# A change to a kernel

A Trainium2 kernel in Tile. Each change is traced through the code before it is run; then its result is given, and at the end why.

## The inputs

The reference program's inputs, by name, type and shape:

~~~text
x: float32 [8, 128, 36, 36]
L0_conv_c0: float32 [1, 128, 1, 1]
L0_conv_w_x: float32 [128, 128, 1, 1]
L0_conv_b_x: float32 [128]
L0_conv_w_qx: float32 [128, 128, 3, 3]
L0_conv_w_qc: float32 [128, 128, 3, 3]
L0_conv_w_kx: float32 [128, 128, 3, 3]
L0_conv_w_kc: float32 [128, 128, 3, 3]
L0_conv_w_vx: float32 [128, 128, 3, 3]
L0_conv_w_vc: float32 [128, 128, 3, 3]
L0_conv_w_z: float32 [128, 256, 1, 1]
L0_conv_b_z: float32 [128]
L0_conv_w_n: float32 [128, 256, 1, 1]
L0_conv_b_n: float32 [128]
L0_conv_w_h: float32 [128, 384, 1, 1]
L0_conv_b_h: float32 [128]
L0_conv_w_o: float32 [128, 128, 1, 1]
L0_conv_b_o: float32 [128]
L1_attn_mask: bool [4, 512]
L1_attn_Wq: float32 [128, 128]
L1_attn_bq: float32 [128]
L1_attn_Wk: float32 [128, 128]
L1_attn_bk: float32 [128]
L1_attn_w: float32 [128]
L1_attn_bw: float32 [1]
L1_ffn_gate_w: float32 [64, 128]
L1_ffn_gate_b: float32 [64]
L1_ffn_weight1: float32 [64, 129, 512]
L1_ffn_weight2: float32 [64, 513, 128]
~~~

## The kernel

This version passes the check below. Parts that the changes do not touch are left out, as marked.

~~~python
# ... lines 1 to 5 stand in the diff
from concourse.masks import make_identity
from concourse._compat import with_exitstack
F32 = mybir.dt.float32
AF = mybir.ActivationFunctionType
ALU = mybir.AluOpType
AX = mybir.AxisListType
NB, C, H, W = 8, 128, 36, 36
N = H * W
HV, WV = H - 2, W - 2
HW = W // 2
D = HV * WV
CH = 432
NCH = N // CH
RC = H // NCH
T = 108
NT = N // T
TPC = CH // T
KT = [(j, min(128, N - j)) for j in range(0, N, 128)]
NKT = len(KT)
REM = KT[-1][1]
DT = 116
DTILES = [(o, min(DT, D - o)) for o in range(0, D, DT)]
# ... lines 28 to 30 left out
E, HID, O = 64, 512, 128
NHC = HID // 128
EG = 4
NGR = E // EG
NF = 8
FIVES = 4 * 5 * (NF // 2)
SLOTS = []
for m in range(NF // 2):
    for i in range(2):
        half = (m + i) % 2
        SLOTS.append((m, [slice(64 * half + 32 * h, 64 * half + 32 * h + 32) for h in range(2)]))
# ... lines 42 to 54 stand in the diff
    tc: tile.TileContext,
    x: bass.AP,
    c0: bass.AP,
    w_x: bass.AP,
    b_x: bass.AP,
    w_q: bass.AP,
    w_k: bass.AP,
# ... lines 62 to 80 left out
):
    nc = tc.nc
    mm = nc.tensor.matmul
    ctx.enter_context(tc.manual_schedule())
    const = ctx.enter_context(tc.tile_pool(name="const", bufs=1))
    small = ctx.enter_context(tc.tile_pool(name="small", bufs=3))
    dram = ctx.enter_context(
        tc.tile_pool(name="dram", bufs=1, space=bass.MemoryType.DRAM)
    )
    def loaded(ap, name, pool=const, tag=None):
# ... lines 91 to 97 stand in the diff
    pooled = const.tile([128, E, NB], F32, tag="pooled", name="pooled")
    ident = const.tile([128, 128], F32, tag="ident", name="ident")
    make_identity(nc, ident)
    eod = dram.tile([NB, E, O], F32, tag="eod", name="eod")
    with ExitStack() as loop, ExitStack() as score:
        def pool(name, bufs, stack=loop, side="left", space=bass.MemoryType.SB):
            return stack.enter_context(
                tc.tile_pool(name=name, bufs=bufs, side=side, space=space)
# ... lines 106 to 112 stand in the diff
        kstp = pool("kstp", 3, score, "right")
        qfp = pool("qfp", NF + 1, score, "right")
        lp = pool("lp", 3, score, "right")
        rpp = pool("rpp", 3, score, "right")
        acc = pool("acc", 2, score, "right")
        ps_d = pool("ps_d", 2, score, "right", bass.MemoryType.PSUM)
        ps_n = pool("ps_n", 4, space=bass.MemoryType.PSUM)
        def big_tile(name):
            return big.tile([128, NT * 128], F32, tag="big", name=name)
        def chunk_tile(name):
            return chunks.tile([128, CH], F32, tag="chunk", name=name)
        def aux(name):
            return ps_n.tile([128, 512], F32, tag="n", name=name)
        xs = {}
# ... lines 127 to 147 stand in the diff
        nc.gpsimd.memset(ones, 1.0)
        gavg = const.tile([C, C], F32, tag="gavg", name="gavg")
        gavg3 = gavg.rearrange("p (g r) -> p g r", r=C // G)
        nc.gpsimd.memset(gavg, G / C)
        nc.gpsimd.affine_select(
            out=gavg3, in_=gavg3, compare_op=ALU.is_ge, fill=0.0, base=0,
            pattern=[[-(C // G), G], [0, C // G]], channel_multiplier=1,
        )
        nc.gpsimd.affine_select(
# ... lines 157 to 178 stand in the diff
            ve = small.tile(shape, F32, tag="ve", name="ve")
            nc.vector.tensor_scalar(ve, var, eps, None, ALU.add)
            return ve
        def rsqrt(dst, ve):
# ... lines 183 to 188 stand in the diff
            return (True, rest)
        behind = [0]
        def bmm(out, lhsT, rhs, **kw):
            behind[0] += max(out.free_size(), 128) + 20
            mm(out, lhsT, rhs, **kw)
        def turned_to(out, in_, identity):
            behind[0] += 148
            nc.tensor.transpose(out, in_, identity)
        def conv_turns(taps, rows, y0, dst, inner):
# ... lines 198 to 200 left out
            for j in range(4):
# ... lines 202 to 207 left out
                ps = ps.rearrange("p (a b) -> p a b", b=HW)
                for (t0, cols), used in ((even, j < 3), (odd, j > 0)):
                    if used:
                        d = dst[:, :, cols]
                        m = ps[:, :, t0 : t0 + d.shape[-1]]
                        if j == 0 or (j == 1 and cols is odd[1]):
                            nc.vector.tensor_copy(d, m)
                        elif j == 2 and cols is odd[1]:
                            nc.vector.tensor_sub(d, d, m)
# ... lines 217 to 248 stand in the diff
                nc.vector.bn_stats(st[:, c, :], r[:, c * CH : (c + 1) * CH])
                yield step()
            mv = small.tile([C, 2], F32, tag="gn_mv", name="gn_mv")
            nc.vector.bn_aggr(mv, st)
            yield matmuls(1)
            pm = aux("pm")
            bmm(pm[:, :1], gavg, mv[:, 0:1], start=True, stop=True)
            yield TAKE
            gm = small.tile([C, 1], F32, tag="gm", name="gm")
            nc.vector.tensor_copy(gm, pm[:, :1])
            dev = small.tile([C, 1], F32, tag="dev", name="dev")
            nc.vector.tensor_sub(dev, mv[:, 0:1], gm)
            nc.vector.scalar_tensor_tensor(dev, dev, dev, mv[:, 1:2], ALU.mult, ALU.add)
            yield matmuls(1)
            pv = aux("pgv")
# ... lines 264 to 269 stand in the diff
            wxn = chunk_tile("wxn")[:, :C]
            nc.gpsimd.tensor_scalar(wxn, wx_s, rs, None, ALU.mult)
            yield matmuls(3)
            pb = aux("pb")
            bmm(pb[:, :1], wxn, gm, start=True, stop=True)
            yield TAKE
# ... lines 276 to 278 left out
            for c in range(NCH):
# ... lines 280 to 292 left out
                yield step()
                eng.tensor_sub(u[:, 2], e1, o0)
                eng.tensor_sub(u[:, 3], o1, o0)
                yield matmuls(1)
        convolved = {}
        def grid(t, width):
# ... lines 299 to 304 stand in the diff
                )
        def layer0(b):
            r = xs[b][:, :N]
# ... lines 308 to 316 stand in the diff
                    wv_t, (r0, nr), 1, grid(v[:, r0 * WV : (r0 + nr) * WV], WV), True
                )
            yield matmuls(1)
            vw = big_tile("vw")[:DT, : NDT * C].rearrange("p (j c) -> p j c", c=C)
            for g in range(0, NDT, 4):
                some = DTILES[g : g + 4]
                tp = aux("pvw")
# ... lines 324 to 339 left out
                q = chunk_tile("q0")
# ... lines 341 to 404 left out
        def signs():
            sign = big_tile("sign")[:, : NF * 128]
            nc.gpsimd.memset(sign, 0.0)
            for n, first, half in ((5, 0, sign[:, : NF * 64]), (6, FIVES, sign[:, NF * 64 :])):
                groups = NF * 64 >> n
                for r in range(n):
                    v = half.rearrange("p (g h b l) -> p g h b l", g=groups, b=2, l=2**r)
                    for bit, value in ((0, -1.0), (1, 1.0)):
                        w = v[:, :, :, bit, :]
                        nc.gpsimd.affine_select(
                            out=w, in_=w, compare_op=ALU.not_equal, fill=value, base=-first - r,
                            pattern=[[-n, groups], [0, 2 ** (n - 1 - r)], [0, 2**r]],
# ... lines 417 to 445 stand in the diff
            nc.vector.tensor_copy(cs_s, pcs2[:, :, 0])
            nc.vector.tensor_scalar(fb_s, pcs2[:, :, 1], -SHIFT, None, ALU.add)
# ... lines 448 to 459 stand in the diff
            st = small.tile([128, NKT, 6], F32, tag="ln_st", name="ln_st")
            mv = small.tile([128, NKT, 2], F32, tag="ln_mv", name="ln_mv")
            nc.gpsimd.memset(mv, 1.0)
            yield matmuls(2)
            for g in range(0, NKT, 4):
                tp = aux("tpl")
                some = list(range(g, min(g + 4, NKT)))
# ... lines 467 to 481 left out
            full = N // 128
            nc.sync.dma_start(
                tokd[b][: full * 128].rearrange("(t p) c -> p t c", p=128), tok[:, :full, :]
            )
            o, n = KT[-1]
            nc.sync.dma_start(tokd[b][o : o + n], tok[:n, NKT - 1, :])
# ... lines 488 to 494 stand in the diff
            rs = small.tile([128, NKT], F32, tag="ln_rs", name="ln_rs")
# ... lines 496 to 516 stand in the diff
                tp = aux("tpc")
                some = list(range(g, min(g + 4, NKT)))
                for t in some:
                    o, n = KT[t]
                    turned_to(
                        tp[:, (t - g) * 128 : (t - g) * 128 + n], xh[:n, t, :C], ident[:n, :n]
                    )
                yield TAKE
                lo, hi = KT[g][0], KT[some[-1]][0] + KT[some[-1]][1]
                nc.vector.tensor_copy(xT[:, lo:hi], tp[:, : hi - lo])
                yield matmuls()
            xr = two.tile([128, C + 1], F32, tag="xr", name="xr")
# ... lines 529 to 555 stand in the diff
            bmm(pq[:, :CH], a_q[:, q * 128 : (q + 1) * 128], xT[:, c * CH : (c + 1) * CH],
               start=True, stop=True)
            yield TAKE
            nc.scalar.activation(qf[:, 0, :], pq[:, :CH], AF.Exp, bias=fb_s[:, q : q + 1])
            nc.gpsimd.tensor_scalar(
                qf[:, 1, :], qf[:, 0, :], cs_s[:, q : q + 1], None, ALU.mult
# ... lines 562 to 568 stand in the diff
                t2 = big_tile("t2").rearrange("p (t c) -> p t c", c=128)
                mv = two.tile([T, NT, 2], F32, tag="t2_mv", name="t2_mv")
                attended[b] = (t2, mv)
            t2, mv = attended[b]
# ... lines 573 to 603 stand in the diff
                    t2[:T, at, :], pa[:, :C], inv, t2[:T, at, :], ALU.mult, ALU.add
                )
# ... lines 606 to 622 stand in the diff
        def gate_logits(b, chunks):
            t2, mv = attended[b]
            if b not in logits:
                logits[b] = (
                    big_tile("probs")[:E, :N],
                    small.tile([E, NCH], F32, tag="mx", name="mx"),
                )
            pr, mx = logits[b]
# ... lines 631 to 637 left out
            def turned(c, name):
                tp = aux("tp2")
                for j in range(TPC):
                    turned_to(tp[:, j * T : (j + 1) * T], t2[:T, c * TPC + j, :], ident[:T, :T])
                return tp, chunk_tile(name)
            for c in chunks:
                tp, tt = turned(c, "t2T")
# ... lines 645 to 663 stand in the diff
                nc.vector.tensor_copy(xc, tp[:, :CH])
                yield matmuls(2)
                pg = aux("pg")
                bmm(pg[:E, :CH], gw_s, xc, start=True, stop=True)
                yield TAKE
# ... lines 669 to 673 left out
        def gate_tokens(b):
            t2, _ = attended.pop(b)
            pr, mx = logits.pop(b)
            nm = small.tile([E, 1], F32, tag="nm", name="nm")
            yield step()
            nc.vector.tensor_reduce(nm, mx, AX.X, ALU.max, negate=True)
            yield step(2)
            tot = small.tile([E, 1], F32, tag="tot", name="tot")
            nc.scalar.activation(pr, pr, AF.Exp, bias=nm, accum_out=tot)
            yield step(2)
# ... lines 684 to 691 stand in the diff
            gt = big_tile("gt")[:E, :N]
            nc.vector.match_replace(out=gt, in_to_replace=top, in_values=pr, imm_value=0.0)
            yield step(2)
            (nc.vector if b == NB - 1 else nc.gpsimd).tensor_sub(gt, pr, gt)
            nc.sync.dma_start(gd[b], gt)
            yield matmuls(3)
            half = NT // 2
# ... lines 699 to 719 left out
        def drain(*gens):
            for g in gens:
                for _ in g:
                    pass
        order = list(range(NKT - 1))
        order.insert(5, NKT - 1)
        units = [(b, c, j) for b in range(NB) for c in range(NCH) for j in order]
        slots = []
# ... lines 728 to 743 stand in the diff
            qf = qfp.tile([128, 2, CH], F32, tag="qf", name="qf")
            qf_of[b, c, q] = qf
            return query_block(b, c, q, qf)
        def products(u, k, part, outs):
            b, c, j = units[u]
            kf = kf_of[u]
            if j < NKT - 1:
                q, rows = SLOTS[k]
                for h in range(2):
# ... lines 753 to 781 stand in the diff
            u, k = slots[p]
            lq = lq_of[u, k // 2]
            o = 2 * (k % 2)
            mult = nc.vector.tensor_mul
            rem = units[u][2] == NKT - 1
            if k in DVE_PAIRS and not rem:
                if k == DVE_PAIRS[0]:
                    live["d"] = acc.tile([128, CH], F32, tag="accd", name="accd")
                    mult(live["d"], ns[0], lq[:, o, :])
                    mult(ns[1], ns[1], lq[:, o + 1, :])
                    nc.vector.tensor_add(live["d"], ns[1], live["d"])
                else:
                    for h in range(2):
                        mult(ns[h], ns[h], lq[:, o + h, :])
                    for h in range(2):
# ... lines 797 to 836 stand in the diff
                says = next(self[0], None)
                if says is None:
                    self.popleft()
                self.wants_matmuls, rest = says or (True, 0)
                self.ready = p + rest
            def due(self, p, wants_matmuls):
# ... lines 843 to 876 stand in the diff
            rem = j == NKT - 1
            if k == 0:
                prefetch(u + 2)
                if c == 0 and j == 1:
                    if b > 0:
# ... lines 882 to 891 stand in the diff
            if pending and pending[0][0] <= p:
                exps(p, *pending.popleft()[1:])
            last = p + 1 == len(slots) or slots[p + 1][0] != u
            if j == order[-1] and u + 1 < len(units) and k % 3:
                used = IN_TURN.index(SLOTS[k][0]) + 1
                if used < NF:
# ... lines 898 to 909 stand in the diff
            tc.tile_pool(name="wts", bufs=4, side="right", reuse_waits="tile")
        )
        hidp = ctx.enter_context(tc.tile_pool(name="hidp", bufs=2, side="right"))
        biases = ctx.enter_context(tc.tile_pool(name="biases", bufs=1, side="right"))
        ps_last = ctx.enter_context(
            tc.tile_pool(name="ps_last", bufs=4, side="right", space=bass.MemoryType.PSUM)
        )
        def load_experts(g):
            es = slice(g * EG, (g + 1) * EG)
            w1 = wts.tile([128, EG, HID], F32, tag="w1", name="w1")
            nc.sync.dma_start(w1, weight1[es, :128, :].rearrange("e d h -> d e h"))
            w2 = wts.tile([128, EG, NHC * O], F32, tag="w2", name="w2")
            nc.sync.dma_start(
                w2, weight2[es, :HID, :].rearrange("e (p c) o -> p e (c o)", c=NHC)
            )
# ... lines 925 to 932 stand in the diff
        pooled_s = biases.tile([128, E, 32], F32, tag="pooled_s", name="pooled_s")
        nc.gpsimd.memset(pooled_s, 0.0)
        nc.gpsimd.tensor_copy(pooled_s[:, :, : NB - 1], pooled[:, :, : NB - 1])
        drain(*urgent)
        drain(gate_tokens(NB - 1))
    last = ctx.enter_context(tc.tile_pool(name="last", bufs=1))
    def aux(name):
        return ps_last.tile([128, 512], F32, tag="aux", name=name)
    nc.vector.tensor_copy(pooled_s[:, :, NB - 1], pooled[:, :, NB - 1])
    gates, res = [], []
    for b in range(NB):
        if b % 2 == 0:
            gates.append(last.tile([128, N], F32, tag=f"gates{b}", name="gates"))
        nc.sync.dma_start(gates[b // 2][E * (b % 2) : E * (b % 2) + E], gd[b])
        res.append(big_tile("res")[:, :N])
        nc.sync.dma_start(res[b], t2d[b])
    out_s = last.tile([128, NGR, O], F32, tag="out_s", name="out_s")
    hidden, hidden_t, sums_of = {}, {}, {}
    def inner(g):
        ph = aux("phid")
# ... lines 953 to 961 stand in the diff
    def turned(g):
        x = hidden.pop(g)
        pt = aux("phT")
        for c in range(NHC):
            nc.tensor.transpose(pt[:, c * 128 : (c + 1) * 128], x[:, c::NHC], ident)
# ... lines 967 to 997 left out
        eos.append(last.tile([128, O], F32, tag=f"eo{h}", name="eo"))
# ... lines 999 to 1012 left out
def kernel(**inputs):
# ... lines 1014 to 1025 left out
    weight1, weight2 = a["L1_ffn_weight1"], a["L1_ffn_weight2"]
# ... lines 1027 to 1031 left out
        "w_q": taps(conv["w_qx"]),
        "w_k": taps(conv["w_kx"]),
        "w_v": taps(conv["w_vx"]),
        "w_vc": taps(conv["w_vc"]),
# ... lines 1036 to 1054 left out
    for name, v in laid.items():
        v = _np.ascontiguousarray(v)
        arrays[f"in_{name}_dram"] = v
        args.append(
            nc.dram_tensor(
# ... lines 1060 to 1062 left out
    args.append(nc.dram_tensor("out_0_dram", (NB, C, N), F32, kind="ExternalOutput").ap())
# ... lines 1064 to 1067 left out
~~~

## The check

Each version is built for the chip and then run in the instruction-level simulator with its race detector on. The run must end, and the outputs must be finite and agree with the reference within bounds. A version can fail by a data race, a semaphore race, a deadlock, NaN or inf, wrong values, a read of memory that it has not written, or a refusal by the build. The simulator fills memory that was never written with NaN and refuses most reads of bytes that still belong to an earlier tile. Tile gives a tile its slot at its first write; tiles of one tag take their slots in the order in which the code first writes them, while other ready work may be reordered; a deadlock over slots is found when the kernel is built. The race detector takes semaphore waits and drains, with what follows from them, as order. Queue order serves between TensorE's matmuls and transposes, except in the row-tile case below; on another engine it does not order a compute instruction's write after an earlier compute instruction's read, whatever the distance. It also counts as data races, when nothing orders them, two engines on one PSUM bank and 32-partition quadrant, reads included; two matmuls from different row tiles of one tiling mode into one bank and quadrant; and two Pool instructions in which different Q7 cores both read or both write the same 16 partitions, the cores being counted from each operand's start partition. A wait on an engine's compute instruction covers its earlier compute instructions. Most reads of SBUF or PSUM bytes last written under another tensor's name are refused, padding included.

## Change 1, to the kernel above

~~~diff
--- before.py
+++ after.py
@@ -1,5 +1,6 @@
 from collections import deque
 from contextlib import ExitStack
+from itertools import chain
 import concourse.bass as bass
 import concourse.tile as tile
 from concourse import mybir
@@ -42,13 +43,14 @@
     SLOTS.append((NF // 2 + m, [slice(64 * h, 64 * h + 64) for h in range(2)]))
 NP = len(SLOTS)
 IN_TURN = [m + i for m in range(NF // 2) for i in (0, NF // 2)]
-FIRST = 6
-NES = 9
 LAG = 3
 SHIFT = 6.5
 DVE_PAIRS = (2, 5, 8, 11)
-PACE = 350
-REM_SLOTS = [([q + m for m in range(NF // 2)], rows) for q, rows in SLOTS[:3]]
+PACE = 400
+HALVES = [slice(0, 64), slice(64, 128)]
+REM_BANKS = [[(q + i, rows) for i in range(2) for rows in HALVES] for q in (0, 2)]
+REM_BANKS.append([(NF // 2 + i, slice(0, 128)) for i in range(4)])
+REM_SLOTS = [REM_BANKS[:2], REM_BANKS[2:]]
 @with_exitstack
 def kernel_body(
     ctx: ExitStack,
@@ -91,7 +93,8 @@
         t = pool.tile(list(ap.shape), F32, tag=tag or name, name=name)
         nc.sync.dma_start(t, ap)
         return t
-    kd = [dram.tile([NKT, 128, NF * 128], F32, tag=f"kd{b % 2}", name=f"kd{b}") for b in range(NB)]
+    kd = [dram.tile([128, NF, N], F32, tag=f"kd{b % 2}", name=f"kd{b}") for b in range(NB)]
+    krd = [dram.tile([128, NF, 2 * REM], F32, tag=f"krd{b % 2}", name=f"krd{b}") for b in range(NB)]
     tokd = [dram.tile([N, C], F32, tag=f"tokd{b % 2}", name=f"tokd{b}") for b in range(NB)]
     t2d = [dram.tile([C, N], F32, tag=f"t2d{b}", name=f"t2d{b}") for b in range(NB)]
     gd = [dram.tile([E, N], F32, tag=f"gd{b}", name=f"gd{b}") for b in range(NB)]
@@ -106,7 +109,7 @@
             )
         big = pool("big", 8, ctx)
         chunks = pool("chunks", 8)
-        etp = pool("etp", NES)
+        etp = pool("etp", NKT + 1)
         one = pool("one", 1)
         two = pool("two", 2)
         kfp = pool("kfp", 3, score, "right")
@@ -127,21 +130,34 @@
         def load_x(b):
             xs[b] = big_tile(f"x{b}")
             nc.sync.dma_start(xs[b][:, :N], x[b])
+        raw_taps, turned_taps = {}, {}
+        def load_raw_taps(w, name):
+            h = big_tile(name)[:, : 12 * C].rearrange("p (y j c) -> p y j c", y=3, j=4)
+            g = w.rearrange("i (y x) o -> i y x o", x=3)
+            g1 = chunk_tile("g1")[:, : 3 * C].rearrange("p (y c) -> p y c", y=3)
+            nc.sync.dma_start(h[:, :, 0, :], g[:, :, 0, :])
+            nc.sync.dma_start(h[:, :, 3, :], g[:, :, 2, :])
+            nc.sync.dma_start(g1, g[:, :, 1, :])
+            raw_taps[name] = (h, g1)
         load_x(0)
         wx_s = loaded(w_x, "w_x")
         bx_s = loaded(b_x, "b_x")
+        load_raw_taps(w_k, "wk_t")
+        w_in = [loaded(w, "w_in", chunks, "chunk") for w in (wq1, wk1)]
+        load_raw_taps(w_v, "wv_t")
+        load_raw_taps(w_q, "wq_t")
         wh_s = loaded(w_h, "w_h")
         bh_s = loaded(b_h, "b_h")
         wo_s = loaded(w_o, "w_o")
         bo_s = loaded(b_o, "b_o")
         c0_s = loaded(c0, "c0")
-        gw_s = loaded(gate_w, "gate_w")
-        gb_s = loaded(gate_b, "gate_b")
         w1_s = loaded(w1v, "w1v")
         bq_s = loaded(bq1, "bq1")
         bk_s = loaded(bk1, "bk1")
         bw_s = const.tile([128, 1], F32, tag="bw", name="bw_s")
         nc.sync.dma_start(bw_s, bw.to_broadcast([128, 1]))
+        gw_s = loaded(gate_w, "gate_w")
+        gb_s = loaded(gate_b, "gate_b")
         neg_half = const.tile([128, NT], F32, tag="neg_half", name="neg_half")
         nc.gpsimd.memset(neg_half, -0.5)
         ones = const.tile([128, 128], F32, tag="ones", name="ones")
@@ -157,22 +173,38 @@
             out=gavg3, in_=gavg3, compare_op=ALU.is_ge, fill=0.0, base=C // G - 1,
             pattern=[[C // G, G], [0, C // G]], channel_multiplier=-1,
         )
+        pairs = const.tile([128, 2, 2], F32, tag="pairs", name="pairs")
+        nc.gpsimd.memset(pairs, 0.0)
+        for s in range(2):
+            nc.gpsimd.memset(pairs[64 * s : 64 * s + 64, 1, s : s + 1], 1.0)
+            for o in (32 * s, 64 + 32 * s):
+                nc.gpsimd.memset(pairs[o : o + 32, 0, s : s + 1], 1.0)
+        by_key = const.tile([128, 2, REM], F32, tag="by_key", name="by_key")
+        for s in range(2):
+            nc.vector.tensor_reduce(
+                by_key[:, s, :], ident.rearrange("p (b m) -> p m b", m=REM), AX.X, ALU.add
+            )
         xpad = one.tile([C, H + 2, W + 2], F32, tag="xpad", name="xpad")
         nc.gpsimd.memset(xpad, 0.0)
         xwin = one.tile([C, 4, (H + 2) * HW], F32, tag="xwin", name="xwin")
         for r in (0, H + 1):
             nc.gpsimd.memset(xwin[:, :, r * HW : (r + 1) * HW], 0.0)
-        wvc_s = big_tile("wvc_s")[:, : 9 * C]
-        nc.sync.dma_start(wvc_s, w_vc.rearrange("i t o -> i (t o)"))
-        pv = aux("pv")
-        for t in range(9):
-            mm(pv[:, :1], wvc_s[:, t * C : (t + 1) * C], c0_s, start=(t == 0), stop=(t == 8))
-        vc = small.tile([C, 1], F32, tag="vc", name="vc")
-        nc.vector.tensor_copy(vc, pv[:, :1])
-        ph = aux("ph")
-        mm(ph[:, :1], wh_s[:, 2, :], vc, start=True, stop=True)
         hb = const.tile([C, 1], F32, tag="hb", name="hb")
-        nc.vector.tensor_add(hb, ph[:, :1], bh_s)
+        def context():
+            wvc_s = big_tile("wvc_s")[:, : 9 * C]
+            nc.sync.dma_start(wvc_s, w_vc.rearrange("i t o -> i (t o)"))
+            yield
+            pv = aux("pv")
+            for t in range(9):
+                mm(pv[:, :1], wvc_s[:, t * C : (t + 1) * C], c0_s, start=(t == 0), stop=(t == 8))
+            yield
+            vc = small.tile([C, 1], F32, tag="vc", name="vc")
+            nc.vector.tensor_copy(vc, pv[:, :1])
+            yield
+            ph = aux("ph")
+            mm(ph[:, :1], wh_s[:, 2, :], vc, start=True, stop=True)
+            yield
+            nc.vector.tensor_add(hb, ph[:, :1], bh_s)
         LNEXP = "natural_log_exp_and_others"
         nc.scalar.preload_act_table_set(LNEXP)
         def plus_eps(var, eps, shape):
@@ -183,6 +215,7 @@
             p, f = dst.shape
             nc.gpsimd.tensor_tensor(dst, ve, neg_half[:p, :f], ALU.pow)
         TAKE = (False, 1)
+        ASIDE = (None, 1)
         def step(rest=1):
             return (False, rest)
         def matmuls(rest=0):
@@ -217,32 +250,29 @@
                         else:
                             nc.vector.tensor_add(d, m, d)
                 yield matmuls()
-        turned_taps = {}
-        def load_taps(w, name):
+        def turn_taps(name, eng):
+            h, g1 = raw_taps[name]
+            half = chunk_tile("half")[:, : 3 * C].rearrange("p (y c) -> p y c", y=3)
+            eng.tensor_add(half, h[:, :, 0, :], h[:, :, 3, :])
+            eng.tensor_scalar(half, half, 0.5, None, ALU.mult)
+            eng.tensor_scalar(g1, g1, 0.5, None, ALU.mult)
+            eng.tensor_add(h[:, :, 1, :], half, g1)
+            eng.tensor_sub(h[:, :, 2, :], half, g1)
+            turned_taps[name] = dram.tile([C, 12 * C], F32, tag=name, name=f"{name}_d")
+            nc.sync.dma_start(turned_taps[name], h.rearrange("p y j c -> p (y j c)"))
+        def load_taps(name):
+            if name in raw_taps:
+                return raw_taps.pop(name)[0]
             t = big_tile(name)[:, : 12 * C]
-            h = t.rearrange("p (y j c) -> p y j c", y=3, j=4)
-            if name in turned_taps:
-                nc.sync.dma_start(t, turned_taps[name])
-                return h
-            g = w.rearrange("i (y x) o -> i y x o", x=3)
-            g1 = chunk_tile("g1")[:, : 3 * C].rearrange("p (y c) -> p y c", y=3)
-            nc.sync.dma_start(h[:, :, 0, :], g[:, :, 0, :])
-            nc.sync.dma_start(h[:, :, 3, :], g[:, :, 2, :])
-            nc.sync.dma_start(g1, g[:, :, 1, :])
-            half = chunk_tile("half")[:, : 3 * C].rearrange("p (y c) -> p y c", y=3)
-            nc.vector.tensor_add(half, h[:, :, 0, :], h[:, :, 3, :])
-            nc.vector.tensor_scalar(half, half, 0.5, None, ALU.mult)
-            nc.vector.scalar_tensor_tensor(h[:, :, 1, :], g1, 0.5, half, ALU.mult, ALU.add)
-            nc.vector.scalar_tensor_tensor(h[:, :, 2, :], g1, -0.5, half, ALU.mult, ALU.add)
-            turned_taps[name] = dram.tile([C, 12 * C], F32, tag=name, name=f"{name}_d")
-            nc.sync.dma_start(turned_taps[name], t)
-            return h
+            nc.sync.dma_start(t, turned_taps[name])
+            return t.rearrange("p (y j c) -> p y j c", y=3, j=4)
         taps = {}
         def normal(b):
             if b not in xs:
                 load_x(b)
             r = xs[b][:, :N]
-            taps["k"] = load_taps(w_k, "wk_t")
+            if b > 0:
+                taps["k"] = load_taps("wk_t")
             yield step(4)
             st = small.tile([C, NCH, 6], F32, tag="gn_st", name="gn_st")
             for c in range(NCH):
@@ -264,6 +294,8 @@
             bmm(pv[:, :1], gavg, dev, start=True, stop=True)
             yield TAKE
             ve = plus_eps(pv[:, :1], 1e-5, [C, 1])
+            if b == 0:
+                turn_taps("wk_t", nc.vector)
             yield step(2)
             rs = small.tile([C, 1], F32, tag="gn_rs", name="gn_rs")
             rsqrt(rs, ve)
@@ -299,6 +331,8 @@
             return t.rearrange("p (a b) -> p a b", b=width)
         def conv_keys(b):
             k = convolved["k"] = big_tile("k0")
+            if b == 0:
+                taps["k"] = load_taps("wk_t")
             for r0, nr in KROWS:
                 yield from conv_turns(
                     taps["k"], (r0, nr), 1, grid(k[:, r0 * WV : (r0 + nr) * WV], WV), True
@@ -308,9 +342,9 @@
             k = convolved.pop("k")
             while gates:
                 yield step()
-            wv_t = load_taps(w_v, "wv_t")
+            wv_t = load_taps("wv_t")
             v = big_tile("v0")
-            wq_t = load_taps(w_q, "wq_t")
+            wq_t = load_taps("wq_t")
             yield matmuls(3)
             for r0, nr in KROWS:
                 yield from conv_turns(
@@ -417,29 +451,31 @@
                             channel_multiplier=1,
                         )
             return sign
+        feat = {}
         def features(sign):
-            feat = []
-            for name, wt in (("a_q", wq1), ("a_k", wk1)):
-                wt_s = chunk_tile("w_in")[:, :C]
-                nc.sync.dma_start(wt_s, wt)
+            for name, wt_s in zip(("a_q", "a_k"), w_in):
                 tp = aux("w_t")
                 nc.tensor.transpose(tp[:, :C], wt_s, ident)
+                yield
                 wT = chunk_tile("wT")[:, :C]
                 nc.vector.tensor_copy(wT, tp[:, :C])
+                yield
                 a = const.tile([C, NF * 128], F32, tag=name, name=name)
                 for o in range(0, NF * 128, 512):
                     pa = aux("pa")
                     mm(pa, wT, sign[:, o : o + 512], start=True, stop=True)
+                    yield
                     nc.vector.tensor_copy(a[:, o : o + 512], pa)
-                feat.append(a)
-            a_q, a_k = feat
+                feat[name] = a
             wb = small.tile([128, 2], F32, tag="wb", name="wb")
             nc.vector.tensor_copy(wb[:, 0:1], w1_s)
             nc.vector.tensor_add(wb[:, 1:2], bq_s, bk_s)
+            yield
             pcs = aux("pcs")
             for q in range(NF):
                 mm(pcs[:, 2 * q : 2 * q + 2], sign[:, q * 128 : (q + 1) * 128], wb,
                    start=True, stop=True)
+            yield
             cs_s = const.tile([128, NF], F32, tag="cs", name="cs_s")
             fb_s = const.tile([128, NF], F32, tag="fb", name="fb_s")
             pcs2 = pcs[:, : 2 * NF].rearrange("p (q t) -> p q t", t=2)
@@ -448,12 +484,14 @@
             absw = small.tile([128, 1], F32, tag="absw", name="absw")
             nc.vector.tensor_scalar(absw, w1_s, -1.0, None, ALU.mult)
             nc.vector.tensor_tensor(absw, absw, w1_s, ALU.max)
+            yield
             psw = aux("psw")
             mm(psw[:, :1], ones, absw, start=True, stop=True)
+            yield
             eb_s = const.tile([128, 1], F32, tag="eb", name="eb_s")
             nc.vector.tensor_sub(eb_s, bw_s, psw[:, :1])
-            return a_q, a_k, cs_s, fb_s, eb_s
-        prepared, made = {}, set()
+            feat.update(cs_s=cs_s, fb_s=fb_s, eb_s=eb_s)
+        prepared, made, covered = {}, set(), {}
         def tokens(b):
             r = xs.pop(b)
             tok = big_tile("tok")[:, : NKT * C].rearrange("p (t c) -> p t c", c=C)
@@ -488,7 +526,7 @@
             for t, (o, n) in enumerate(KT):
                 nc.vector.bn_stats(st[:n, t, :], tok[:n, t, :])
                 nc.vector.bn_aggr(mv[:n, t, :], st[:n, t, :])
-                if t % 3 == 2:
+                if t % 2 == 1:
                     yield step()
             ve = plus_eps(mv[:, :, 1], 1e-5, [128, NKT])
             yield step(2)
@@ -496,21 +534,14 @@
             rsqrt(rs, ve)
             xh = big_tile("xh")[:, : NKT * (C + 1)].rearrange("p (t c) -> p t c", c=C + 1)
             nc.gpsimd.memset(xh[:, :, C : C + 1], 1.0)
-            yield matmuls()
-            for g in range(0, NKT, 4):
-                tp = aux("tpn")
-                some = list(range(g, min(g + 4, NKT)))
-                for t in some:
-                    o, n = KT[t]
-                    turned_to(tp[:n, (t - g) * C : (t - g + 1) * C], r[:, o : o + n], ident)
-                yield TAKE
-                for t in some:
-                    n = KT[t][1]
-                    nc.vector.tensor_scalar(
-                        xh[:n, t, :C], tp[:n, (t - g) * C : (t - g + 1) * C],
-                        mv[:n, t, 0:1], rs[:n, t : t + 1], ALU.subtract, ALU.mult,
-                    )
-                yield matmuls()
+            yield ASIDE
+            for t, (o, n) in enumerate(KT):
+                nc.gpsimd.tensor_scalar(
+                    xh[:n, t, :C], tok[:n, t, :], mv[:n, t, 0:1], rs[:n, t : t + 1],
+                    ALU.subtract, ALU.mult,
+                )
+                if t % 3 == 2 or t == NKT - 1:
+                    yield ASIDE if t < NKT - 1 else step()
             xT = big_tile("xT")[:, :N]
             yield matmuls(2)
             for g in range(0, NKT, 4):
@@ -529,27 +560,35 @@
             for i in range(TPC):
                 nc.sync.dma_start(xr[32 * i : 32 * i + REM], xh[:REM, NKT - 1, :])
             prepared[b] = (xh, xT, xr)
-        def keys(b, tiles):
+        def keys(b, lo, hi):
             xT = prepared[b][1]
+            n = hi - lo
+            first = b == 0 and lo == 0
+            if first:
+                kf_of[0] = kfp.tile([128, NF, 128], F32, tag="kf", name="kf")
+            if hi == N:
+                kr = one.tile([128, NF, 2, REM], F32, tag="kr", name="kr")
             yield matmuls(1)
-            for t in tiles:
-                o, n = KT[t]
-                for q0 in (0, NF // 2):
-                    some = slice(q0, q0 + NF // 2)
-                    pk = aux("pk1").rearrange("p (q t) -> p q t", t=128)
-                    for q in range(NF // 2):
-                        bmm(pk[:, q, :n], a_k[:, (q0 + q) * 128 : (q0 + q + 1) * 128],
-                           xT[:, o : o + n], start=True, stop=True)
-                    yield TAKE
-                    ks = kstp.tile([128, NF // 2, 128], F32, tag="ks", name="ks")
-                    nc.scalar.activation(ks[:, :, :n], pk[:, :, :n], AF.Exp)
-                    kd3 = kd[b][t].rearrange("p (q t) -> p q t", t=128)[:, some, :]
-                    nc.sync.dma_start(kd3[:, :, :n], ks[:, :, :n])
-                    if n == REM:
-                        nc.sync.dma_start(kd3[:, :, n : 2 * n], ks[:, :, :n])
-                    if q0 > 0:
-                        made.add((b, t))
-                    yield matmuls()
+            for q in range(NF):
+                pk = aux("pk1")[:, :n]
+                bmm(pk, a_k[:, q * 128 : (q + 1) * 128], xT[:, lo:hi], start=True, stop=True)
+                yield TAKE
+                ks = kf_of[0][:, q, :] if first else kstp.tile(
+                    [128, CH], F32, tag="ks", name="ks")[:, :n]
+                nc.scalar.activation(ks, pk, AF.Exp)
+                nc.sync.dma_start(kd[b][:, q, lo:hi], ks)
+                if hi == N:
+                    for x in range(2):
+                        nc.gpsimd.tensor_scalar(
+                            kr[:, q, x, :], ks[:, n - REM :],
+                            pairs[:, q // (NF // 2), x : x + 1], None, ALU.mult,
+                        )
+                yield matmuls()
+            if hi == N:
+                nc.sync.dma_start(krd[b], kr.rearrange("p q x t -> p q (x t)"))
+            done = covered.setdefault(b, set())
+            done.update(range(lo, hi))
+            made.update((b, t) for t, (o, m) in enumerate(KT) if done.issuperset(range(o, o + m)))
         def query_block(b, c, q, qf):
             xT = prepared[b][1]
             pq = aux("pq1")
@@ -562,7 +601,6 @@
             )
             yield matmuls()
         attended = {}
-        whole = set()
         def attend(b, c, es):
             xh, _, xr = prepared[b]
             if c == 0:
@@ -573,31 +611,22 @@
             own = range(c * TPC, (c + 1) * TPC)
             for at in own:
                 nc.sync.dma_start(t2[:T, at, :], tokd[b][at * T : (at + 1) * T])
-            def attended_to(i, some):
-                pa = aux("pa1")[:T, : C + 1]
-                for j in some:
+            for i, at in enumerate(own):
+                sums = two.tile([T, C + 1], F32, tag="sums", name="sums")
+                for some in (range(6), range(6, NKT)):
+                    pa = aux("pa1")[:T, : C + 1]
+                    for j in some:
+                        if j < NKT - 1:
+                            e, v = es[j][:, i * T : (i + 1) * T], xh[:, j, :]
+                        else:
+                            rows = slice(32 * i, 32 * i + REM)
+                            e, v = es[j][rows, :T], xr[rows]
+                        bmm(pa, e, v, start=(j == some[0]), stop=(j == some[-1]))
+                    yield TAKE
                     if j < NKT - 1:
-                        e, v = es[j][:, i * T : (i + 1) * T], xh[:, j, :]
-                    else:
-                        rows = slice(32 * i, 32 * i + REM)
-                        e, v = es[j][rows, :T], xr[rows]
-                    bmm(pa, e, v, start=(j == some[0]), stop=(j == some[-1]))
-                return pa
-            sums = one.tile([T, TPC, C + 1], F32, tag="sums", name="sums")
-            for i in range(TPC):
-                pa = attended_to(i, order[:FIRST])
-                yield TAKE
-                nc.vector.tensor_copy(sums[:, i, :], pa)
-                if i == TPC - 1:
-                    live_es[0] -= FIRST
-                yield matmuls()
-            while len(es) < NKT:
-                yield step()
-            yield matmuls()
-            for i, at in enumerate(own):
-                pa = attended_to(i, order[FIRST:])
-                yield TAKE
-                nc.vector.tensor_add(pa, pa, sums[:, i, :])
+                        nc.vector.tensor_copy(sums, pa)
+                        yield matmuls()
+                nc.vector.tensor_add(pa, pa, sums)
                 inv = small.tile([T, 1], F32, tag="inv", name="inv")
                 nc.vector.reciprocal(inv, pa[:, C : C + 1])
                 nc.vector.scalar_tensor_tensor(
@@ -606,17 +635,12 @@
                 st = small.tile([T, 6], F32, tag="t2_st", name="t2_st")
                 nc.vector.bn_stats(st, t2[:T, at, :])
                 nc.vector.bn_aggr(mv[:, at, :], st)
-                if i == TPC - 1:
-                    live_es[0] -= NKT - FIRST
                 yield matmuls()
             if c == NCH - 1:
                 prepared.pop(b)
-                whole.add(b)
             if b == NB - 1:
                 yield from gate_logits(b, [c])
         def gating(b):
-            while b not in whole:
-                yield step()
             yield from gate_logits(b, range(NCH))
             yield from gate_tokens(b)
         logits = {}
@@ -645,19 +669,16 @@
                 yield TAKE
                 nc.vector.tensor_copy(tt, tp[:, :CH])
                 nc.sync.dma_start(t2d[b][:, c * CH : (c + 1) * CH], tt)
-                yield matmuls(1)
-                tp = aux("tp3")
-                for j in range(TPC):
-                    turned_to(tp[:T, j * C : (j + 1) * C], tt[:, j * T : (j + 1) * T], ident)
-                yield TAKE
-                for j in range(TPC):
-                    t = c * TPC + j
-                    nc.vector.tensor_scalar(
-                        t2[:T, t, :], tp[:T, j * C : (j + 1) * C],
-                        mv[:, t, 0:1], rs[:, t - tiles[0] : t - tiles[0] + 1],
-                        ALU.subtract, ALU.mult,
+                yield matmuls()
+            yield ASIDE
+            for c in chunks:
+                for t in range(c * TPC, (c + 1) * TPC):
+                    (nc.gpsimd if chunks[-1] > chunks[0] or c < NCH - 1 else nc.vector).tensor_scalar(
+                        t2[:T, t, :], t2[:T, t, :], mv[:, t, 0:1],
+                        rs[:, t - tiles[0] : t - tiles[0] + 1], ALU.subtract, ALU.mult,
                     )
-                yield matmuls(1)
+                yield ASIDE if c < chunks[-1] else step()
+            yield matmuls(1)
             for c in chunks:
                 tp, xc = turned(c, "xc")
                 yield TAKE
@@ -684,8 +705,11 @@
             inv = small.tile([E, 1], F32, tag="ginv", name="ginv")
             nc.vector.reciprocal(inv, tot)
             yield step()
-            nc.scalar.activation(pr, pr, AF.Copy, scale=inv)
-            yield step(2)
+            if b == NB - 1:
+                nc.scalar.activation(pr, pr, AF.Copy, scale=inv)
+            else:
+                nc.gpsimd.tensor_scalar(pr, pr, inv, None, ALU.mult)
+            yield step(3)
             top = small.tile([E, 8], F32, tag="top", name="top")
             nc.vector.max(out=top, in_=pr)
             yield step()
@@ -728,16 +752,15 @@
         for u, (b, c, j) in enumerate(units):
             slots += [(u, k) for k in range(len(REM_SLOTS) if j == NKT - 1 else NP)]
         kf_of, qf_of, lq_of, live = {}, {}, {}, {}
-        def ends(u, k):
-            return k % 2 == 1 or (units[u][2] == NKT - 1 and k == len(REM_SLOTS) - 1)
         def prefetch(u):
-            if u < len(units):
+            if u < len(units) and u not in kf_of:
                 b, c, j = units[u]
                 assert (b, j) in made
                 n = 128 if j < NKT - 1 else 32
                 kf = kfp.tile([128, NF, 128], F32, tag="kf", name="kf")
+                o = KT[j][0]
                 nc.sync.dma_start(
-                    kf[:, :, :n], kd[b][j].rearrange("p (q t) -> p q t", t=128)[:, :, :n]
+                    kf[:, :, :n], kd[b][:, :, o : o + n] if j < NKT - 1 else krd[b]
                 )
                 kf_of[u] = kf
         def new_block(b, c, q):
@@ -753,29 +776,29 @@
                     mm(outs[h][:, :CH], kf[rows[h], q, :], qf_of[b, c, q][rows[h], part, :],
                        start=True, stop=True)
                 return
-            blocks, rows = REM_SLOTS[k]
-            for i, q in enumerate(blocks):
-                for h in range(2):
-                    for s in range(TPC):
-                        mm(outs[h][32 * s : 32 * s + 32, i * T : (i + 1) * T], kf[rows[h], q, :32],
-                           qf_of[b, c, q][rows[h], part, s * T : (s + 1) * T],
-                           start=True, stop=True)
+            for out, bank in zip(outs, REM_SLOTS[k]):
+                for i, (q, rows) in enumerate(bank):
+                    mm(out[32 * i : 32 * i + 32, :CH], kf[rows, q, :32],
+                       qf_of[b, c, q][rows, part, :], start=True, stop=True)
+        def banks(u, k):
+            return 2 if units[u][2] < NKT - 1 else len(REM_SLOTS[k])
         def denominators(p):
             if p >= len(slots):
                 return
             u, k = slots[p]
             d = ps_d.tile([128, 2, 512], F32, tag="d", name="d")
-            products(u, k, 0, [d[:, h, :] for h in range(2)])
+            n = banks(u, k)
+            products(u, k, 0, [d[:, h, :] for h in range(n)])
             if k % 2 == 0:
                 lq_of[u, k // 2] = lp.tile([128, 4, CH], F32, tag="lq", name="lq")
             lq = lq_of[u, k // 2]
             o = 2 * (k % 2)
-            nc.scalar.activation(lq[:, o : o + 2, :], d[:, :, :CH], AF.Ln)
-            if ends(u, k):
-                some = lq[:, : o + 2, :]
+            nc.scalar.activation(lq[:, o : o + n, :], d[:, :n, :CH], AF.Ln)
+            if k % 2 == 1:
+                some = lq[:, : o + n, :]
                 nc.scalar.activation(some, some, AF.Exp, scale=-1.0)
         def numerators(p):
-            ns = [ps_n.tile([128, 512], F32, tag="n", name="n") for _ in range(2)]
+            ns = [ps_n.tile([128, 512], F32, tag="n", name="n") for _ in range(banks(*slots[p]))]
             products(*slots[p], 1, ns)
             return [ps[:, :CH] for ps in ns]
         def terms(p, ns):
@@ -797,40 +820,46 @@
                         nc.vector.tensor_add(live["d"], ns[h], live["d"])
             else:
                 rp = rpp.tile([128, 2, CH], F32, tag="rp", name="rp")
-                for h in range(2):
-                    mult(rp[:, h, :], ns[h], lq[:, o + h, :])
-                if k == 0:
+                for h, n in enumerate(ns):
+                    mult(rp[:, h, :], n, lq[:, o + h, :])
+                if rem:
+                    live.setdefault("rem", []).extend(rp[:, h, :] for h in range(len(ns)))
+                elif k == 0:
                     live["r"] = rp
                 elif k == 1:
                     live["p"] = acc.tile([128, 2, CH], F32, tag="accp", name="accp")
                     nc.gpsimd.tensor_add(live["p"], live["r"], rp)
                 else:
                     nc.gpsimd.tensor_add(live["p"], live["p"], rp)
-            if ends(u, k):
+            if k % 2 == 1:
                 lq_of.pop((u, k // 2))
         def sums(u):
             s = live.pop("p")
             nc.gpsimd.tensor_add(s[:, 0, :], s[:, 0, :], s[:, 1, :])
-            if units[u][2] < NKT - 1:
-                d = live.pop("d")
-                nc.gpsimd.tensor_add(d, s[:, 0, :], d)
-                return d
-            d = s[:, 0, :T]
-            nc.gpsimd.tensor_add(s[:, 0, : 2 * T], s[:, 0, : 2 * T], s[:, 0, 2 * T :])
-            nc.gpsimd.tensor_add(d, d, s[:, 0, T : 2 * T])
+            d = live.pop("d")
+            nc.gpsimd.tensor_add(d, s[:, 0, :], d)
             return d
-        es, live_es = {}, [0]
+        es = {}
         def exps(p, u, d):
             b, c, j = units[u]
-            while live_es[0] == NES:
+            while urgent and len(es.get((b, c), ())) == 1:
                 urgent.run(p)
             e = etp.tile([128, CH], F32, tag="e", name="e")
-            live_es[0] += 1
             nc.scalar.activation(e[:, : d.shape[-1]], d, AF.Exp, bias=eb_s)
-            of_chunk = es.setdefault((b, c), {})
-            of_chunk[j] = e
-            if len(of_chunk) == FIRST:
-                urgent.append(attend(b, c, of_chunk))
+            es.setdefault((b, c), {})[j] = e
+            if len(es[b, c]) == NKT:
+                urgent.append(attend(b, c, es.pop((b, c))))
+        def rem_scores(p, u, rps):
+            yield matmuls(1)
+            ps = aux("rem")
+            for h, rp in enumerate(rps):
+                for i in range(TPC):
+                    mm(ps[32 * i : 32 * i + 32, :T], by_key.rearrange("p x m -> p (x m)"),
+                       rp[:, i * T : (i + 1) * T], start=(h == 0), stop=(h == len(rps) - 1))
+            behind[0] += 3 * (T + 20)
+            yield TAKE
+            exps(p + 2, u, ps[:, :T])
+            yield matmuls()
         class Lane(deque):
             wants_matmuls, ready = True, 0
             def run(self, p):
@@ -843,34 +872,45 @@
                 return self and self.wants_matmuls == wants_matmuls and self.ready <= p
         first_of_all, urgent, gates, background = lanes = [Lane() for _ in range(4)]
         balance = [0]
-        def take_turns(p):
+        def take_turns(p, k):
             for lane in lanes:
-                if lane.due(p, False):
+                if k not in DVE_PAIRS or lane is first_of_all:
+                    if lane.due(p, False):
+                        lane.run(p)
+                elif lane.due(p, None):
                     lane.run(p)
-        def matmul_turn(p):
+        def matmul_turn(p, k):
             before = behind[0]
             for lane in lanes:
                 while lane.due(p, True) and behind[0] == before:
-                    if lane is not first_of_all and balance[0] < 0:
+                    paced = balance[0] < 0 or k + 1 in DVE_PAIRS
+                    if lane is not first_of_all and paced or lane is gates and urgent:
                         break
                     lane.run(p)
-            balance[0] = min(balance[0] - (behind[0] - before) + PACE, PACE)
-        load_x(1)
+            balance[0] = min(balance[0] - (behind[0] - before) + PACE, 2 * PACE)
         drain(normal(0))
+        for name in ("wv_t", "wq_t"):
+            turn_taps(name, nc.gpsimd)
         sign = signs()
         drain(conv_keys(0))
-        a_q, a_k, cs_s, fb_s, eb_s = features(sign)
-        drain(layer0(0), tokens(0), keys(0, order[:3]))
+        aside = chain(context(), features(sign))
+        for i, _ in enumerate(layer0(0)):
+            if i > 8:
+                next(aside, None)
+        drain(aside)
+        a_q, a_k, cs_s, fb_s, eb_s = (feat[n] for n in ("a_q", "a_k", "cs_s", "fb_s", "eb_s"))
+        drain(tokens(0), keys(0, 0, 128))
         for i, q in enumerate(IN_TURN):
             if i < 3:
                 drain(new_block(0, 0, q))
             else:
                 first_of_all.append(new_block(0, 0, q))
-        urgent.append(keys(0, order[3:]))
-        for u in range(2):
-            prefetch(u)
         for p in range(LAG):
             denominators(p)
+        drain(keys(0, 128, 512))
+        prefetch(1)
+        for lo, hi in ((512, 896), (N - REM, N), (896, N - REM)):
+            urgent.append(keys(0, lo, hi))
         pending = deque()
         for p, (u, k) in enumerate(slots):
             b, c, j = units[u]
@@ -882,10 +922,10 @@
                         gates.append(gating(b - 1))
                     if b + 1 < NB:
                         background.extend(
-                            (normal(b + 1), conv_keys(b + 1), layer0(b + 1), tokens(b + 1),
-                             keys(b + 1, range(NKT)))
+                            (normal(b + 1), conv_keys(b + 1), layer0(b + 1), tokens(b + 1))
+                            + tuple(keys(b + 1, o, o + CH) for o in range(0, N, CH))
                         )
-            take_turns(p)
+            take_turns(p, k)
             ns = numerators(p)
             denominators(p + LAG)
             terms(p, ns)
@@ -898,12 +938,14 @@
                     first_of_all.append(new_block(*units[u + 1][:2], IN_TURN[used]))
             elif j == order[-2] and last and u + 2 < len(units):
                 first_of_all.append(new_block(*units[u + 2][:2], IN_TURN[0]))
-            matmul_turn(p)
-            if last:
+            matmul_turn(p, k)
+            if last and rem:
+                first_of_all.append(rem_scores(p, u, live.pop("rem")))
+            elif last:
                 pending.append((p + 7, u, sums(u)))
         while pending:
             exps(p, *pending.popleft()[1:])
-        take_turns(len(slots))
+        take_turns(len(slots), 0)
         assert not first_of_all and not gates and not background
         score.close()
         wts = ctx.enter_context(
@@ -925,8 +967,8 @@
             return w1, w2
         urgent.run(len(slots))
         experts = [load_experts(g) for g in range(4)]
-        b1_s = biases.tile([NGR, EG, HID], F32, tag="b1", name="b1_s")
-        nc.sync.dma_start(b1_s, weight1[:, 128, :].rearrange("(g q) h -> g q h", q=EG))
+        b1_s = biases.tile([E, HID], F32, tag="b1", name="b1_s")
+        nc.sync.dma_start(b1_s, weight1[:, 128, :])
         b2_s = biases.tile([128, O], F32, tag="b2", name="b2_s")
         for h in range(2):
             nc.sync.dma_start(b2_s[E * h : E * (h + 1)], weight2[:, HID, :])
@@ -953,9 +995,9 @@
         for q in range(EG):
             mm(ph[32 * q : 32 * q + 32, :], pooled_s[:, g * EG + q, :], experts[g][0][:, q, :],
                start=True, stop=False)
-        of_group = ident[:NGR, g : g + 1].to_broadcast([NGR, 32])
         for q in range(EG):
-            mm(ph[32 * q : 32 * q + 32, :], of_group, b1_s[:, q, :], start=False, stop=True)
+            own = ident[:E, g * EG + q : g * EG + q + 1].to_broadcast([E, 32])
+            mm(ph[32 * q : 32 * q + 32, :], own, b1_s, start=False, stop=True)
         x = hidp.tile([128, HID], F32, tag="hid", name="hid")
         nc.scalar.activation(x, ph, AF.Gelu)
         hidden[g] = x
~~~

### Trace

1. The hunks in order.
- Constants: FIRST and NES go, PACE becomes 400, `REM_BANKS` has three banks, `REM_SLOTS` has two slots.
- DRAM: `kd` is now [128, 8, 1296], `krd` is [128, 8, 32]. `etp` grows from 9 to 12.
- Taps are loaded raw and then turned. `w_in` goes into `chunks`. The gate loads move later.
- `pairs` and `by_key` are new in `const`. `context()` and `features()` become generators.
- `ASIDE`; `xh` is made from `tok` on Pool.
- `keys(b, lo, hi)` with `kr`, `covered` and `made`.
- `attend` uses two PSUM groups per token tile; `gating` loses its wait on `whole`.
- `gate_logits` normalizes `t2` in place; `pr` is scaled on Pool except for the last image.
- `prefetch`, `products`, `denominators`, `terms`, `rem_scores`, `exps`, the turns and the start-up.
- `b1_s` is [64, 512].

2. Does the remainder product compute the right thing? REM = 1296 - 1280 = 16. `REM_BANKS[0]` is (0, 0:64), (0, 64:128), (1, 0:64), (1, 64:128), written to quadrants 0 to 3. Bank 1 holds q = 2 and 3. Bank 2 holds q = 4 to 7 with 128 rows. `pairs[:, 0, s]` is one on 32s.. and 64+32s.., so each 64-row product picks one 32-row group per x. `pairs[:, 1, s]` is one on 64 rows. These are the groups of `SLOTS`. Each bank and quadrant of a bank gets one row tile. Closed by `out[32 * i : 32 * i + 32, :CH]`.

3. Does `by_key` fold correctly? `ident` viewed as `p (b m) -> p m b` with m=16 and reduced gives one where p % 16 == m. Product row 32i + 16x + t has p % 16 == t, so eight rows per key are summed, and three `rp` slices accumulate. Both halves of each 32 output rows carry the keys. `attend` reads `32 * i : 32 * i + REM`. The `start=(h == 0)` matmul clears its own quadrant only, so the four i groups are independent. Closed.

4. Are key tiles made before `prefetch` asserts? Image 0: `keys(0, 0, 128)` fills `kf_of[0]` and (128, 512) covers tiles 1 to 3. Tile 4 is needed at u=2, slot 24. Query blocks take slots 0 to 4 and leave the balance at -260. Slot 5 is paced, slot 6 starts the generator, slot 7 is barred by `k + 1 in DVE_PAIRS`. The eight products land at 8, 9, 11, 12, 14, 15, 17, 18, and `made` grows at 20. The remainder follows at about 21 to 30, needed at slot 36. Tiles 7 to 9 are done at about 30, needed at 62. Closed by these counts.

5. `etp`: eleven tiles of a chunk plus one of the next fill 12. The second `exps` of the next chunk runs `while urgent and len(...) == 1`, so the `attend` reads are written first. Closed.

6. `rpp` has 3 slots. The remainder unit ends at slot 61 with A and B (slots 60, 61) held in `live["rem"]`. `rem_scores` is appended after the matmul turn of 61. Slot 62 takes it to `yield matmuls(1)`, so its matmuls are written in the turn of slot 63. Before that, `terms` wrote C at 62 and D at 63, and C is still held by `live["r"]`. All three slots are occupied at D's first write. Is that a cycle? D waits for the remainder matmuls. On TensorE they stand behind `numerators(63)` and `denominators(66)`. The first has its `ps_n` slots; the second needs a `ps_d` slot freed by an earlier Ln and the third `lp` slot. The remainder's own `n` slot is free, since slot 63 holds two of four. None needs D. No dependency cycle follows, provided the build lets TensorE work pass the blocked DVE write; what `manual_schedule` does is not printed. A residual risk remains.

7. The Pool memsets of `pairs`. `memset(pairs, 0.0)` starts at partition 0. Then for s=0: [0:64], [0:32], [64:96]; for s=1: [64:128], [32:64], [96:128]. The GPSIMD page of the Trainium skill says consecutive Pool instructions are no barrier between the Q7 cores. The check counts cores from each operand's start partition. `pairs[0:64, 1, 0:1]` has cores 2 and 3 write partitions 32-63. `pairs[32:64, 0, 1:2]` has cores 0 and 1 write 32-63.

8. Is that pair ordered? The byte sets are disjoint: offset 8 of each partition against offset 4. Neither reads the other, so no data dependency calls for a wait. Both overlap the zero memset, and a wait on that orders each behind it, not the two against one another. The same holds for `pairs[64:128, 1, 1:2]`, where cores 2 and 3 write 96-127, against `pairs[96:128, 0, 1:2]`, where cores 0 and 1 do.

9. Could neighbours order them? The next printed Pool instruction is `nc.gpsimd.memset(xpad, 0.0)`, starting at 0, so its cores 6 and 7 write 96-127 right after cores 0 and 1 did in `pairs[96:128]`. It touches another tile and has no cause to wait. The check counts two different cores writing the same 16 partitions as a data race, and queue order is not listed as order between them. The `by_key` reduce between them is on DVE and reads `ident`, so it orders nothing here. This follows to a race, unless the builder's tracking is coarser than bytes and adds waits.

10. Remaining places. `own` is `ident[:64, col]` broadcast to 32 columns, K=64 on both sides, selecting row 4g+q of `b1_s`: correct. Pool operands in `turn_taps`, `xh`, `kr` and the `t2` normalization are all SBUF, and `plus_eps` keeps the PSUM read on DVE. `kr` with hi == N reads `ks[:, n - REM:]`, 16 columns for n=16 and n=432. `hb` is written in `context()`, drained before `tokens(0)`; its use inside `layer0` stands in unprinted lines. `feat` is filled before it is unpacked. The SBUF total cannot be formed.

11. Weighing. The arithmetic, the key timing and the `etp` count close. The `rpp` hold in step 6 is possible trouble but shows no real cycle. The memsets of steps 7 to 9 are met early, on any schedule that adds no wait between them. The forecast is a data race between Pool instructions on `pairs` or against the following `xpad` memset, with moderate confidence because the tracking granularity is not printed.

Verdict before the run: it fails with a data race (chance of passing: 42 in 100).

### Result

The version passed the check.

## Why change 1 passed

A near version produced NaN or inf:

~~~text
NonfiniteError: kd0_65 has 131072 nan elements, 100%
~~~

From that version to this one:

~~~diff
--- before.py
+++ after.py
@@ -577,6 +577,5 @@
                     [128, CH], F32, tag="ks", name="ks")[:, :n]
                 nc.scalar.activation(ks, pk, AF.Exp)
-                if not first:
-                    nc.sync.dma_start(kd[b][:, q, lo:hi], ks)
+                nc.sync.dma_start(kd[b][:, q, lo:hi], ks)
                 if hi == N:
                     for x in range(2):
~~~

The easiest place to break is key tile 0 of image 0, which now has two consumers. `keys(0, 0, 128)` writes its exponentials straight into `kf_of[0]`, and no `prefetch` call asks for unit 0. That SBUF tile serves only unit 0. `units` repeats j = 0 for every query chunk, so units 11 and 22 (c = 1 and 2) allocate a new `kf` and load `kd[b][:, :, o : o + n]` with o = 0 and n = 128.

Those bytes come only from `nc.sync.dma_start(kd[b][:, q, lo:hi], ks)` on the first call. The near version put it under `if not first:`. The message counts 131072 NaN elements, which is 128 partitions × 8 blocks × 128 keys, exactly this region. That `kd0_65` names this load's source is likely, from the name and the count.

`made.update` runs whether or not the store was issued, so `assert (b, j) in made` passes in both versions. It records that `keys` was traced, not that DRAM was written. With the store unconditional, the two calls over 0 to 512 and the three urgent ones over 512 to 1296 cover every column. The deciding rule comes from the check's statement and the message: memory never written is filled with NaN, and `NonfiniteError` reports it in `kd0_65`.

The trace in hindsight. No step visited the write of `kd[0]` by the first call. Step 4 took "`keys(0, 0, 128)` fills `kf_of[0]`" as enough and followed only `made`. Running `units` past the first chunk shows units 11 and 22 loading tile 0 from DRAM, and so shows which line must have stored it.

Steps 7 to 9 led to the wrong forecast. They quoted the memsets `pairs[64 * s : 64 * s + 64, 1, s : s + 1]` and `pairs[o : o + 32, 0, s : s + 1]`, counted the cores properly, and then assumed that no wait stands between writes to disjoint bytes of one tile, or between them and the `xpad` memset that follows. No printed line shows the waits the builder adds. The passing version keeps these lines, and its race detector reported nothing, so either order was added or the pair was not counted; which one is not shown. For the chip, the Trainium skill's GPSIMD page describes stale reads across cores. These are constant writes to disjoint bytes, and that page does not say they do harm.

To carry over. When a first tile is produced directly in SBUF to skip its load, follow later loop passes that reload the same tile from DRAM and confirm that the DRAM store still happens. A bookkeeping set such as `made` proves a store only if it is updated under the same condition as the store.
